# A change to a kernel

A Trainium2 kernel in raw Bass. Each change is traced through the code before it is run; then its result is given, and at the end why.

## The kernel

This version passes the check below. Parts that the changes do not touch are left out, as marked.

~~~python
import concourse.bass as bass
from concourse import mybir
from contextlib import ExitStack
import math
B, L, D = 4, 512, 512
P = 128
TB = L // P
NT = B * TB
DC = D // P
H, DN, DR, DV = 16, 128, 64, 128
QL, KVL = 384, 128
QC = QL // P
AW = QL + KVL + DR
# ... lines 14 to 17 left out
PSCALE = 4096.0
ROUND = 12582912.0
QMAX = 127.0
def decoder_layer(nc, x, fside, ctxw, w_qa, q_norm_w, w_qb, w_kva, kv_norm_w, w_kvb, w_o,
                  router_w, w1, w2, w3, rope_tab, out):
    fp32, fp16, bf16, u32 = mybir.dt.float32, mybir.dt.float16, mybir.dt.bfloat16, mybir.dt.uint32
    ALU, ACT, AX = mybir.AluOpType, mybir.ActivationFunctionType, mybir.AxisListType
    RMAX = bass.bass_isa.ReduceOp.max
    es = ExitStack()
    def sem(name):
        return es.enter_context(nc.semaphore(name))
    def at(t, off, n):
        return t[:, off:off + n] if isinstance(off, int) else t[:, bass.ds(off, n)]
    x1_dram = nc.dram_tensor("x_after_attention", (B, L, D), fp32, kind="Internal").ap()
    with es:
        ident16 = es.enter_context(nc.sbuf_tensor("ident16", [P, P], fp16))
# ... lines 34 to 36 left out
        scal = es.enter_context(nc.sbuf_tensor("scal", [P, 40], fp32))
        banks = [es.enter_context(nc.psum_tensor(f"bank{i}", [P, 512], fp32)) for i in range(8)]
        half = scal[:, 0:4]
        phalf = scal[:, 4:8]
        amax = scal[:, 8:13]
        amx = scal[:, 13:18]
        ainv = scal[:, 18:23]
        uk = scal[:, 23:24]
        sc_exp = scal[:, 24:25]
        sc_y = scal[:, 25:26]
        sc_kr = scal[:, 26:27]
# ... lines 48 to 53 stand in the diff
        def take(cols, dt=fp32):
            words = cols if dt in (fp32, u32) else (cols + 1) // 2
            a = arena[:, place[0]:place[0] + words]
            place[0] += words
            assert place[0] <= ARENA, place
            return a if dt == fp32 else a.bitcast(dt)
        WA = take(2 * DC * AW, fp16)
        WQ = take(2 * QC * H * DN, fp16)
        WR = take(2 * QC * H * DR, fp16)
        early_free = place[0]
# ... lines 64 to 84 stand in the diff
        CF = take(QL + KVL)
        CH = take(2 * (QL + KVL), fp16)
        KF = take(2 * DR)
        KN = take(3 * P, fp16)
        st6 = take(6)
        mv = take(2)
        small = take(32)
        NEGM, NB, SUM, RC = (small[:, 2 * k:2 * k + 2] for k in range(4))
        R4 = small[:, 8:10]
        rstd = small[:, 10:11]
# ... lines 95 to 114 stand in the diff
        normed = sem("normed")
        amax_done, amax_all, units = sem("amax_done"), sem("amax_all"), sem("units")
        wa_hi, wa_lo = sem("wa_hi"), sem("wa_lo")
        hw_hi, hw_lo = sem("hw_hi"), sem("hw_lo")
        hw_t, hw_teb, hw_tek = sem("hw_t"), sem("hw_teb"), sem("hw_tek")
        hw_q, hw_o = sem("hw_q"), sem("hw_o")
        hw_qh, hw_ql, hw_oh, hw_ol = sem("hw_qh"), sem("hw_ql"), sem("hw_oh"), sem("hw_ol")
        dve_set = sem("dve_set")
        xt_in, ln_stat, ln_agg, ln_var, ln_rstd, xn_made, xn_hi, xn_lo = (
            sem(n) for n in ("xt_in", "ln_stat", "ln_agg", "ln_var", "ln_rstd", "xn_made", "xn_hi", "xn_lo"))
        xn_t, xn_te, qa_mm, kv_mm, sq_done, sv_made, srq_made = (
            sem(n) for n in ("xn_t", "xn_te", "qa_mm", "kv_mm", "sq_done", "sv_made", "srq_made"))
# ... lines 127 to 135 left out
        y_mm, y_added, xa_in, xa_out = sem("y_mm"), sem("y_added"), sem("xa_in"), sem("xa_out")
        TRI = ((0, 0), (0, 1), (1, 0))
# ... lines 138 to 165 stand in the diff
            return QN[:, (h * 2 + hl) * L + tok:(h * 2 + hl) * L + tok + n]
        def qr(par, kind, tok, n):
            return QR[:, (par * 3 + kind) * L + tok:(par * 3 + kind) * L + tok + n]
        def pt(hp, hl, kt, q, n):
            o = ((hp * 2 + hl) * TB + kt) * L + q
            return PT[:, o:o + n]
# ... lines 172 to 193 left out
        XALL = arena[:, XALL_AT:XALL_AT + NT * D]
        place[0] = 0
        WF = [take(TB * D) for _ in range(2)]
        WC = [take(TB * INNER) for _ in range(2)]
        W1S = take(E * D)
        assert place[0] <= early_free
        W3S = take(E * D)
        W1B, W3B, W2B = (take(E * D, bf16) for _ in range(3))
        moe = place[0]
# ... lines 203 to 211 stand in the diff
        QXT = [take(DC * L, bf16) for _ in range(2)]
        QWT = [take(DC * L, bf16) for _ in range(2)]
# ... lines 214 to 216 left out
        RT = take(DC * E)
# ... lines 218 to 221 left out
        XM, WM = [t[:, 48:52] for t in sm], [t[:, 52:56] for t in sm]
# ... lines 223 to 225 left out
        place[0] = moe
# ... lines 227 to 260 left out
        def later_sync(sp):
            def load_weights(u, l, b, after=None):
                w, s, done = ((fside, WF, wf_in), (ctxw, WC, wc_in))[l]
                if after is not None:
                    sp.wait_ge(w_q, after * TB + TB)
                    sp.wait_ge(done, 32)
                sp.dma_start(s[u].rearrange("p (t n) -> p t n", t=TB),
                             w[b].rearrange("(t p) n -> p t n", p=P)).then_inc(done, 16)
            sp.wait_ge(qn_mm, 2 * NPAIR)
# ... lines 270 to 275 left out
            sp.wait_ge(y_added, NPAIR)
# ... lines 277 to 320 left out
        def later_act(act):
# ... lines 322 to 327 left out
            def quantised(r, l, u, kind):
                wid, li = LIN[l][0], layer_of(r, l, u)
                c = wid // P
                made, rounded, tr, te, dst = ((x_q, qx_r, x_t, x_te, QXT), (w_q, qw_r, w_t, w_te, QWT))[kind]
                stride = wid if kind == 0 else D
                rows = (NX[u] if l == 0 else AG[u]) if kind == 0 else HF[u]
# ... lines 334 to 378 left out
        def later_dve(dve):
# ... lines 380 to 387 left out
            def norm_batch(r, u):
                s = r * 2 + u
                X = at(XALL, batch_of(r, u) * TB * D, TB * D)
# ... lines 391 to 433 left out
            def quantise(r, l, u, kind):
                wid, li = LIN[l][0], layer_of(r, l, u)
                vlink = chain(v_own, r * 8 + (l * 4 + kind * 2 + u), 5)
                src = (NX[u] if l == 0 else AG[u]) if kind == 0 else (WF[u] if l == 0 else WC[u])
                dst, sc, made = ((src, XM[u], x_q), (HF[u], WM[u], w_q))[kind]
# ... lines 439 to 460 left out
            def outputs(r, l, u):
# ... lines 462 to 471 left out
                if l == 1:
                    dve.wait_ge(l_out, li * TB + TB)
                    X = at(XALL, batch_of(r, u) * TB * D, TB * D)
# ... lines 475 to 556 left out
        def later_pe(pe):
            def channels(r, l, u):
                wid, li = LIN[l][0], layer_of(r, l, u)
                W, src = (WF[u], NX[u]) if l == 0 else (WC[u], AG[u])
# ... lines 561 to 673 left out
            hidden_t(NT - 1)
            down(NT - 1)
# ... lines 676 to 720 stand in the diff
                load_xt(4 * b + 4)
                load_xt(4 * b + 5)
                load_xt(4 * b + 6)
                store_xa(b - 1)
                load_xa(b)
                load_xt(4 * b + 7)
            store_xa(2)
            load_xa(3)
            later_sync(sp)
        @block.gpsimd
        def _(pool):
            pool.memset(half, -0.5).then_inc(const_made, 1)
            pool.memset(phalf, 0.5).then_inc(const_made, 1)
            pool.memset(eone, math.e).then_inc(const_made, 1)
# ... lines 735 to 748 stand in the diff
            def prep_norm(n):
                pool.wait_ge(sv_made, n + 1)
                pool.tensor_tensor(srq, sv, half[:, 0:2], ALU.pow).then_inc(srq_pow, 1)
            def bias(G, g):
                pool.wait_ge(s_max, G + 1)
                pool.tensor_tensor(NB[:, g % 2:g % 2 + 1], NEGM[:, g % 2:g % 2 + 1], sc_exp, ALU.mult)\
                    .then_inc(s_bias, 1)
            def rope_sum(i):
                pool.wait_ge(r_rot, i + 1)
                pool.tensor_tensor(RT1, RT1, RT2, ALU.add).then_inc(r_sum, 1)
# ... lines 759 to 764 left out
            def pair(i, j, first=False, last=False, prep=None):
                for g in range(8):
# ... lines 767 to 772 left out
                    if prep is not None and j == 0:
                        if g == 0:
# ... lines 775 to 788 stand in the diff
            later_pool(pool)
# ... lines 790 to 797 stand in the diff
                    act.wait_ge(hw_lo, h - 1)
                    act.wait_ge(hw_t, 2 * h - 2)
                B3 = SB.rearrange("p (c h n) -> p c h n", c=QC, h=H)
# ... lines 801 to 841 stand in the diff
                act.wait_ge(kv_mm, n + 1)
                act.activation(square_out[:, QL:QL + KVL], banks[Y_BANK][:, 0:KVL], ACT.Square,
                               accum_out=ssq[:, 1:2]).then_inc(sq_done, 1)
            def prep_scale(n):
                act.wait_ge(srq_made, n + 1)
                if not (isinstance(n, int) and n == 0):
                    act.wait_ge(ch_lo, n)
                act.activation(CF[:, 0:QL], banks[P_BANK][:, 0:QL], ACT.Copy, scale=srq[:, 0:1])
                act.activation(CF[:, QL:QL + KVL], banks[Y_BANK][:, 0:KVL], ACT.Copy,
                               scale=srq[:, 1:2]).then_inc(cf_made, 1)
            def prep_cn(n, par, tile):
                act.wait_ge(ch_lo, n + 1)
                act.activation(part_cn(par, tile), CH.rearrange("p (l c) -> p l c", l=2)[:, :, QL:QL + KVL],
                               ACT.Copy).then_inc(cn_made, 1)
# ... lines 856 to 864 left out
            def pt_evac(i, g):
# ... lines 866 to 869 left out
                hp = (g >> 2) & 1
                dst = PT[:, hp * 4096:(hp + 1) * 4096].rearrange("p (l k q) -> p l k q", l=2, k=TB)
                src = bank16[T_BANK].rearrange("p (l k q) -> p l k q", l=2, k=TB)
                act.activation(dst[:, :, 0:k + 1, k * P:(k + 1) * P], src[:, :, 0:k + 1, :],
                               ACT.Copy).then_inc(pt_te, 1)
            def out_hi(Hd, gpar, slot):
                act.wait_ge(pv_mm, Hd + 1)
                act.activation(ot(gpar, 0, slot, 0, L), banks[O_BANK][:, :], ACT.Copy).then_inc(o_hi, 1)
            def qn_hi_(Hd, h):
                act.wait_ge(qn_mm, Hd + 1)
                act.activation(qn(h, 0, 0, L), banks[Q_BANK][:, :], ACT.Copy).then_inc(qn_hi, 1)
            def rope_hi(i):
# ... lines 882 to 886 left out
                act.activation(v[:, :, 0, :], RT1.rearrange("p (a d) -> p a d", d=DR), ACT.Copy).then_inc(r_hi, 1)
            def pair(i, j, first=False, last=False, prep=None):
                G = 8 * i
                for g in range(8):
# ... lines 891 to 904 left out
                    if prep is not None and j == 0:
                        if g == 0:
                            prep_hi(prep[0])
                        if g == 2:
                            prep_te(prep[0])
# ... lines 910 to 914 left out
                        pt_evac(i, g - 2)
                    elif not first:
# ... lines 917 to 928 stand in the diff
            out_hi(2 * NPAIR - 2, 1, GH - 2)
            pt_evac(NPAIR - 1, 6)
# ... lines 931 to 934 left out
        def _(dve):
            n_set = [0]
            def own(ins):
# ... lines 938 to 1018 stand in the diff
                dve.wait_ge(ln_agg, n + 1)
# ... lines 1020 to 1026 stand in the diff
            def prep_var(n):
                dve.wait_ge(sq_done, n + 1)
                dve.tensor_scalar(sv[:, 0:1], ssq[:, 0:1], ua2[:, 0:1], 1e-6, ALU.mult, ALU.add)
                dve.tensor_scalar(sv[:, 1:2], ssq[:, 1:2], ua2[:, 1:2], 1e-6, ALU.mult, ALU.add).then_inc(sv_made, 1)
            def prep_srq(n):
                dve.wait_ge(srq_pow, n + 1)
                dve.tensor_scalar(srq, srq, amx[:, 0:1], None, ALU.mult).then_inc(srq_made, 1)
            def prep_rope(n, tile):
# ... lines 1035 to 1043 left out
                dve.tensor_tensor(KF[:, DR + 32:DR + 64], ps[:, KVL:KVL + 32], sin1, ALU.mult).then_inc(kr_own, 1)
            def prep_rope_sum(n):
# ... lines 1046 to 1048 left out
                dve.tensor_scalar(KF[:, DR:2 * DR], KF[:, 0:DR], sc_kr, None, ALU.mult).then_inc(kr_own, 1)
                dve.wait_ge(kr_own, 4 * n + 3)
                dve.tensor_copy(KN[:, 0:DR], KF[:, DR:2 * DR])
                dve.tensor_copy(KN[:, P:P + DR], KF[:, DR:2 * DR])
                dve.tensor_copy(KN[:, 2 * P + DR:3 * P], KF[:, DR:2 * DR]).then_inc(kr_own, 1)
                dve.wait_ge(kr_own, 4 * n + 4)
                dve.tensor_tensor(KN[:, DR:P], KF[:, DR:2 * DR], KN[:, 0:DR], ALU.subtract).then_inc(kr_made, 1)
            def prep_split(n):
                dve.wait_ge(cf_made, n + 1)
                if not (isinstance(n, int) and n == 0):
                    dve.wait_ge(ct_t, n)
                    dve.wait_ge(cn_made, n)
# ... lines 1061 to 1072 stand in the diff
                dve.wait_ge(s_mm, G + 1)
                dve.tensor_reduce(NEGM[:, g % 2:g % 2 + 1], banks[S_BANKS[g % 2]][:, 0:n], AX.X, ALU.max,
                                  negate=True).then_inc(s_max, 1)
            def normalise(G, g):
                n, k = ((g & 3) + 1) * P, g % 2
                dve.wait_ge(s_exp, G + 1)
                dve.reciprocal(RC[:, k:k + 1], SUM[:, k:k + 1]).then_inc(s_rc, 1)
                dve.wait_ge(s_rc, G + 1)
                dve.tensor_scalar(R4[:, k:k + 1], RC[:, k:k + 1], PSCALE, None, ALU.mult).then_inc(s_r4, 1)
# ... lines 1082 to 1088 left out
                dve.scalar_tensor_tensor(out=lo, in0=p, scalar=R4[:, k:k + 1], in1=hi, op0=ALU.mult,
                                         op1=ALU.subtract).then_inc(s_lo, 1)
            def out_lo(Hd, gpar, slot):
                dve.wait_ge(o_hi, Hd + 1)
                dve.tensor_tensor(ot(gpar, 1, slot, 0, L), banks[O_BANK][:, :], ot(gpar, 0, slot, 0, L),
                                  ALU.subtract).then_inc(o_lo, 1)
            def qn_lo_(Hd, h):
                dve.wait_ge(qn_hi, Hd + 1)
                dve.tensor_tensor(qn(h, 1, 0, L), banks[Q_BANK][:, :], qn(h, 0, 0, L), ALU.subtract).then_inc(qn_lo, 1)
# ... lines 1098 to 1108 left out
            def rope_out_hi(i, par):
                dve.wait_ge(r_th, i + 1)
                dve.tensor_copy(QR[:, par * 1536:par * 1536 + 1024], bank16[R_BANK]).then_inc(r_teh, 1)
            def rope_out_lo(i, par):
                dve.wait_ge(r_tl, i + 1)
                dve.tensor_copy(QR[:, par * 1536 + 1024:(par + 1) * 1536],
                                bank16[Q_BANK][:, 0:L]).then_inc(r_tel, 1)
            def add_y(q):
                dve.wait_ge(y_mm, q + 1)
                dve.wait_ge(xa_in, 16 * (q >> 3) + 16)
# ... lines 1119 to 1121 left out
            def pair(i, j, first=False, last=False, prep=None):
                G = 8 * i
                for g in range(8):
# ... lines 1125 to 1148 left out
                    if prep is not None and j == 0:
                        if g == 0:
                            prep_xn(prep[0])
                        if g == 1:
                            prep_lo(prep[0])
# ... lines 1154 to 1159 left out
                            prep_split(prep[0])
                    if prep is not None and j == 1 and g == 1:
# ... lines 1162 to 1177 stand in the diff
            qn_lo_(0, 0)
            walk(dve, pair)
# ... lines 1180 to 1182 left out
            for q in range(NPAIR - 5, NPAIR):
                add_y(q)
# ... lines 1185 to 1227 stand in the diff
                for lo, wid, bank, done in ((0, QL, P_BANK, qa_mm), (QL, KVL + DR, Y_BANK, kv_mm)):
                    k = 0
                    for c in range(DC):
                        for a, b in TRI:
                            w = (b * DC + c) * AW + lo
                            last = pe.matmul(banks[bank][:, 0:wid], XNT[:, (a * DC + c) * P:(a * DC + c + 1) * P],
# ... lines 1234 to 1243 stand in the diff
                    pe.wait_ge(r_teh, i + 1)
                for a in range(3):
                    last = pe.transpose(bank16[R_BANK][:, a * P:(a + 1) * P], KN[:, a * P:(a + 1) * P],
                                        ident16[:, :])
                last.then_inc(kr_t, 1)
# ... lines 1249 to 1270 left out
            def rope_t_lo(i):
# ... lines 1272 to 1276 left out
                bank = bank16[Q_BANK]
# ... lines 1278 to 1293 left out
            def scores(i, j, g):
                h, k, bp = g >> 2, g & 3, (i >> 3) & 1
                n, bank = (k + 1) * P, banks[S_BANKS[g % 2]]
# ... lines 1297 to 1310 left out
                pe.matmul(bank[:, q:n], identb[:, :], maskb[:, :], start=False, stop=True).then_inc(s_mm, 1)
# ... lines 1312 to 1347 left out
            def pair(i, j, first=False, last=False, prep=None):
                for g in range(8):
# ... lines 1350 to 1377 left out
                            project(i - back, heads, prep if j == 0 else None)
                    if g >= 2:
# ... lines 1380 to 1393 stand in the diff
            rope_t_lo(0)
            nope_mm(0, 0)
# ... lines 1396 to 1403 left out
def rope_table():
# ... lines 1405 to 1411 left out
    scale = 0.1 * math.log(factor) + 1.0
# ... lines 1413 to 1434 left out
~~~

## The check

Each version is built for the chip and then run in the instruction-level simulator with its race detector on. The run must end, and the outputs must be finite and agree with the reference within bounds. A version can fail by a data race, a semaphore race, a deadlock, NaN or inf, wrong values, a read of memory that it has not written, or a refusal by the build. The simulator fills memory that was never written with NaN and refuses most reads of bytes that still belong to an earlier tile. The race detector takes semaphore waits and drains, with what follows from them, as order. Queue order serves between TensorE's matmuls and transposes, except in the row-tile case below; on another engine it does not order a compute instruction's write after an earlier compute instruction's read, whatever the distance. It also counts as data races, when nothing orders them, two engines on one PSUM bank and 32-partition quadrant, reads included; two matmuls from different row tiles of one tiling mode into one bank and quadrant; and two Pool instructions in which different Q7 cores both read or both write the same 16 partitions, the cores being counted from each operand's start partition. A wait on an engine's compute instruction covers its earlier compute instructions. Most reads of SBUF or PSUM bytes last written under another tensor's name are refused, padding included.

## Change 1, to the kernel above

~~~diff
--- before.py
+++ after.py
@@ -48,6 +48,8 @@
         ua2 = scal[:, 27:29]
         eone = scal[:, 29:30]
         zerof = scal[:, 30:31]
+        qnw, knw = scal[:, 34:37], scal[:, 37:38]
+        amaxq = scal[:, 31:34]
         ARENA = 52200
         arena = es.enter_context(nc.sbuf_tensor("arena", [P, ARENA], fp32))
         place = [0]
@@ -64,21 +66,25 @@
         WO = take(2 * H * D, fp16)
         ROPE = take(2 * TB * 2 * DR)
         fixed = place[0]
-        CT = take(2 * 2 * (QC + 1) * L, fp16)
-        CN = take(2 * 2 * TB * KVL, fp16)
-        KR = take(2 * 3 * L, fp16)
         OT = take(2 * 2 * GH * L, fp16)
+        CT_N, CN_N, KR_N = 2 * (QC + 1) * L, 2 * TB * KVL, 3 * L
+        ODD_AT = 2 * place[0]
+        take(CT_N + CN_N + KR_N, fp16)
+        RT1, RT2 = take(TB * 2 * DR), take(TB * 2 * DR)
+        PF = take(2 * L)
+        PH = take(2 * 2 * L, fp16)
         XA_AT = place[0]
         XA = take(TB * D)
+        RH = take(TB * 2 * 2 * DR, fp16)
+        PT = take(2 * 2 * TB * L, fp16)
+        prepared = place[0]
+        EVEN_AT = 2 * place[0]
+        take(CT_N + CN_N + KR_N, fp16)
+        arena16 = arena[:, :].bitcast(fp16)
         XT = take(D)
         QN = take(2 * 2 * L, fp16)
         QR = take(2 * 3 * L, fp16)
-        RT1, RT2 = take(TB * 2 * DR), take(TB * 2 * DR)
-        RH = take(TB * 2 * 2 * DR, fp16)
         RL = take(TB * 2 * DR, fp16)
-        PF = take(2 * L)
-        PH = take(2 * 2 * L, fp16)
-        PT = take(2 * 2 * TB * L, fp16)
         XN = take(D)
         XH = take(2 * D, fp16)
         XNT = take(2 * D, fp16)
@@ -95,20 +101,20 @@
         ssq, sv, srq = small[:, 12:14], small[:, 14:16], small[:, 16:18]
         veps = small[:, 18:19]
         carry = small[:, 19:20]
-        square_out = take(QL + KVL)
-        end_attn = place[0]
+        square_out = take(QL + KVL, fp16)
+        SO = arena[:, early_free:early_free + H * D]
         place[0] = fixed
-        SA = take(DC * AW)
         SB = take(QC * H * (DN + DR))
         SK = take(H * (DN + DV))
-        SO = take(H * D)
-        qnw, knw = take(QC), take(1)
         HB = take(2 * 2 * QC * DN, fp16)
         HK = take(2 * 2 * 2 * P, fp16)
+        assert place[0] <= XA_AT
+        place[0] = XA_AT + TB * D
+        SA = take(DC * AW)
         HO = take(2 * 2 * D, fp16)
-        HBT = take(2 * QC * P, fp16)
-        HKT = take(2 * 2 * P, fp16)
-        place[0] = end_attn
+        HBT = take(2 * 2 * QC * P, fp16)
+        HKT = take(2 * 2 * 2 * P, fp16)
+        assert place[0] <= prepared
         const_made = sem("const_made")
         tab_in = sem("tab_in")
         wa_in, wb_in, wk_in, wo_in, nw_in = (sem(n) for n in ("wa_in", "wb_in", "wk_in", "wo_in", "nw_in"))
@@ -138,28 +144,31 @@
         S_BANKS, T_BANK, O_BANK, Y_BANK, Q_BANK, R_BANK, P_BANK = (0, 1), 2, 3, 4, 5, 6, 7
         bank16 = [b_[:, :].bitcast(fp16) for b_ in banks]
         bankb = [b_[:, :].bitcast(bf16) for b_ in banks]
-        def part(t, rows, par, tile):
-            v = t.rearrange("p (g a q) -> p g a q", g=2, a=rows)
+        def place_of(par):
             if isinstance(par, int):
-                return v[:, par, :, tile * P:(tile + 1) * P]
-            return v[:, bass.ds(par, 1), :, bass.ds(tile * P, P)].rearrange("p g a q -> p (g a) q")
+                return ODD_AT if par else EVEN_AT
+            return ((par + 1) & 1) * (EVEN_AT - ODD_AT) + ODD_AT
+        def rows_of(par, first, n, rows, tile):
+            v = at(arena16, place_of(par) + first, n).rearrange("p (a q) -> p a q", a=rows)
+            return v[:, :, tile * P:(tile + 1) * P] if isinstance(tile, int) else v[:, :, bass.ds(tile * P, P)]
+        def part_ct(par, tile):
+            return rows_of(par, 0, CT_N, 2 * (QC + 1), tile)
         def part_cn(par, tile):
-            v = CN.rearrange("p (g l t c) -> p g l t c", g=2, l=2, t=TB)
-            if isinstance(par, int):
-                return v[:, par, :, tile, :]
-            return v[:, bass.ds(par, 1), :, bass.ds(tile, 1), :].rearrange("p g l t c -> p (g l) (t c)")
+            return rows_of(par, CT_N, CN_N, 2, tile)
+        def part_kr(par, tile):
+            return rows_of(par, CT_N + CN_N, KR_N, 3, tile)
         def ct(par, hl, chunk, tok, n):
-            return at(CT, par * (2 * 4 * L) + (hl * 4 + chunk) * L + tok, n)
+            return at(arena16, place_of(par) + ((hl * 4 + chunk) * L + tok), n)
         def cn(par, hl, tile):
-            return at(CN, par * (2 * TB * P) + (hl * TB + tile) * P, P)
+            return at(arena16, place_of(par) + (CT_N + (hl * TB + tile) * P), P)
         def kr(par, kind, tok, n):
-            return at(KR, par * (3 * L) + kind * L + tok, n)
+            return at(arena16, place_of(par) + (CT_N + CN_N + kind * L + tok), n)
         def wq(hl, chunk, head):
             return at(WQ, (hl * QC + chunk) * H * DN + head * DN, DN)
         def wr(hl, chunk, pair):
             return at(WR, (hl * QC + chunk) * H * DR + pair * 2 * DR, 2 * DR)
         def wo(hl, head):
-            return at(WO, (hl * H + head) * D, D)
+            return at(WO, head * (2 * D) + hl * D, D)
         def ot(gpar, hl, head, tok, n):
             return at(OT, gpar * (2 * GH * L) + head * L + (hl * GH) * L + tok, n)
         def qn(h, hl, tok, n):
@@ -203,9 +212,9 @@
         NX = [take(TB * D) for _ in range(2)]
         HF = [take(TB * D) for _ in range(2)]
         WSB = [take(D) for _ in range(1)]
-        ones = take(P)
         assert place[0] <= XALL_AT
         place[0] = XALL_AT + NT * D
+        ones = take(P)
         SG = [take(TB * INNER) for _ in range(2)]
         AG = [take(TB * INNER) for _ in range(2)]
         QX = [take(TB * D, bf16) for _ in range(2)]
@@ -676,45 +685,35 @@
         block = es.enter_context(nc.Block())
         @block.sync
         def _(sp):
+            def load_xa(b):
+                src = x[b] if isinstance(b, int) else x[bass.ds(b, 1)].rearrange("a l n -> (a l) n")
+                sp.dma_start(XA.rearrange("p (t n) -> p t n", t=TB),
+                             src.rearrange("(t p) n -> p t n", p=P)).then_inc(xa_in, 16)
             sp.dma_start(SA.rearrange("p (c n) -> p c n", c=DC)[:, :, 0:QL],
                          w_qa.rearrange("(c p) n -> p c n", p=P)).then_inc(wa_in, 16)
             sp.dma_start(SA.rearrange("p (c n) -> p c n", c=DC)[:, :, QL:AW],
                          w_kva.rearrange("(c p) n -> p c n", p=P)).then_inc(wa_in, 16)
+            load_xa(0)
             sp.dma_start(qnw, q_norm_w.rearrange("(c p) -> p c", p=P), allow_slow_non_contiguous=True).then_inc(nw_in, 16)
             sp.dma_start(knw, kv_norm_w.rearrange("(c p) -> p c", p=P), allow_slow_non_contiguous=True).then_inc(nw_in, 16)
             sp.dma_start(SK, w_kvb).then_inc(wk_in, 16)
+            sp.dma_start(ROPE, rope_tab).then_inc(tab_in, 16)
             sp.dma_start(SB.rearrange("p (c n) -> p c n", c=QC),
                          w_qb.rearrange("(c p) n -> p c n", p=P)).then_inc(wb_in, 16)
             sp.dma_start(SO.rearrange("p (h n) -> p h n", h=H),
                          w_o.rearrange("(h p) n -> p h n", p=P)).then_inc(wo_in, 16)
-            sp.dma_start(ROPE, rope_tab).then_inc(tab_in, 16)
             def load_xt(n):
-                if isinstance(n, int) and n == 0:
-                    sp.wait_ge(hw_lo, H)
-                    sp.wait_ge(hw_hi, H)
-                    sp.wait_ge(hw_ql, H)
-                    sp.wait_ge(hw_ol, H)
-                    sp.wait_ge(wa_lo, 1)
-                    sp.wait_ge(hw_o, H)
-                else:
+                if not (isinstance(n, int) and n == TB):
                     sp.wait_ge(xn_made, n)
                 xf = x.rearrange("b l n -> (b l) n")
                 src = xf[n * P:(n + 1) * P, :] if isinstance(n, int) else xf[bass.ds(n * P, P), :]
                 sp.dma_start(XT, src).then_inc(xt_in, 16)
-            def load_xa(b):
-                src = x[b] if isinstance(b, int) else x[bass.ds(b, 1)].rearrange("a l n -> (a l) n")
-                sp.dma_start(XA.rearrange("p (t n) -> p t n", t=TB),
-                             src.rearrange("(t p) n -> p t n", p=P)).then_inc(xa_in, 16)
             def store_xa(b):
                 sp.wait_ge(y_added, 8 * b + 8)
                 dst = x1_dram[b] if isinstance(b, int) else x1_dram[bass.ds(b, 1)].rearrange("a l n -> (a l) n")
                 sp.dma_start(dst.rearrange("(t p) n -> p t n", p=P),
                              XA.rearrange("p (t n) -> p t n", t=TB)).then_inc(xa_out, 16)
                 sp.wait_ge(xa_out, 16 * b + 16)
-            load_xt(0)
-            load_xa(0)
-            with sp.Fori(1, TB) as n:
-                load_xt(n)
             for d in range(4):
                 load_xt(TB + d)
             with sp.Fori(1, 3) as b:
@@ -735,14 +734,13 @@
             for t, fill in ((ident16, 1.0), (identb, 1.0), (identf, 1.0)):
                 pool.memset(t[:, :], 0.0).then_inc(const_made, 1)
             pool.memset(maskb[:, :], 0.0).then_inc(const_made, 1)
-            pool.wait_ge(const_made, 7)
+            pool.memset(KN[:, P + DR:2 * P + DR], 0.0).then_inc(const_made, 1)
+            pool.wait_ge(const_made, 8)
             for t in (ident16, identb, identf):
                 pool.affine_select(out=t[:, :], in_=t[:, :], compare_op=ALU.not_equal, fill=1.0, base=0,
                                    pattern=[[-1, P]], channel_multiplier=1).then_inc(const_made, 1)
             pool.affine_select(out=maskb[:, :], in_=maskb[:, :], compare_op=ALU.is_ge, fill=-1e30, base=0,
                                pattern=[[-1, P]], channel_multiplier=1).then_inc(const_made, 1)
-            pool.wait_ge(amax_done, 1)
-            pool.partition_all_reduce(amx, amax, P, RMAX).then_inc(amax_all, 1)
             def prep_rstd(n):
                 pool.wait_ge(ln_var, n + 1)
                 pool.tensor_tensor(rstd, veps, half[:, 0:1], ALU.pow).then_inc(ln_rstd, 1)
@@ -775,14 +773,15 @@
                             prep_rstd(prep[0])
                         if g == 4:
                             prep_norm(prep[0])
-            pool.wait_ge(hw_lo, H)
-            pool.wait_ge(hw_o, H)
-            pool.wait_ge(hw_ql, H)
-            pool.wait_ge(hw_ol, H)
-            pool.memset(KN[:, P + DR:2 * P + DR], 0.0).then_inc(const_made, 1)
+            prep_rstd(0)
+            pool.wait_ge(amax_done, 1)
+            pool.partition_all_reduce(amx[:, 0:3], amax[:, 0:3], P, RMAX).then_inc(amax_all, 1)
             for n in range(TB):
-                prep_rstd(n)
+                if n + 1 < TB:
+                    prep_rstd(n + 1)
                 prep_norm(n)
+            pool.wait_ge(amax_done, 2)
+            pool.partition_all_reduce(amx[:, 3:5], amax[:, 3:5], P, RMAX).then_inc(amax_all, 1)
             rope_sum(0)
             rope_split(0)
             walk(pool, pair)
@@ -790,8 +789,6 @@
         @block.scalar
         def _(act):
             act.preload_act_table_set("exp_and_others")
-            act.wait_ge(units, 1)
-            act.activation(WA[:, 0:DC * AW], SA, ACT.Copy, scale=ainv[:, 0:1]).then_inc(wa_hi, 1)
             def split_head(h, hp):
                 if not (isinstance(h, int) and h < 2):
                     act.wait_ge(hw_o, h - 1)
@@ -801,41 +798,47 @@
                 src = B3[:, :, h:h + 1, :] if isinstance(h, int) else B3[:, :, bass.ds(h, 1), :]
                 src = src.rearrange("p c a n -> p c (a n)")
                 act.activation(HB[:, hp * 768:hp * 768 + 384].rearrange("p (c n) -> p c n", c=QC),
-                               src[:, :, 0:DN], ACT.Copy, scale=ainv[:, 1:2])
+                               src[:, :, 0:DN], ACT.Copy, scale=ainv[:, 3:4])
                 R3 = WR[:, 0:QC * H * DR].rearrange("p (c n) -> p c n", c=QC)
                 dst = R3[:, :, h * DR:(h + 1) * DR] if isinstance(h, int) else R3[:, :, bass.ds(h * DR, DR)]
-                act.activation(dst, src[:, :, DN:DN + DR], ACT.Copy, scale=ainv[:, 1:2])
+                act.activation(dst, src[:, :, DN:DN + DR], ACT.Copy, scale=ainv[:, 3:4])
                 for kv in range(2):
                     act.activation(HK[:, hp * 512 + kv * 256:hp * 512 + kv * 256 + P],
-                                   at(SK, h * 256 + kv * P, P), ACT.Copy, scale=ainv[:, 2 + kv:3 + kv])
+                                   at(SK, h * 256 + kv * P, P), ACT.Copy, scale=ainv[:, 1 + kv:2 + kv])
                 act.activation(HO[:, hp * 1024:hp * 1024 + D], at(SO, h * D, D), ACT.Copy,
                                scale=ainv[:, 4:5]).then_inc(hw_hi, 1)
-            def head_products(h):
+            def transposed(h, hp):
                 act.wait_ge(hw_t, 2 * h + 2)
-                act.activation(HKT, bank16[1][:, 0:512], ACT.Copy).then_inc(hw_tek, 1)
+                act.activation(HKT[:, hp * 512:(hp + 1) * 512], bank16[1 + 4 * hp][:, 0:512], ACT.Copy).then_inc(hw_tek, 1)
+            def head_products(h, hp):
                 act.wait_ge(hw_q, h + 1)
                 q3 = WQ[:, 0:QC * H * DN].rearrange("p (c n) -> p c n", c=QC)
-                act.activation(q3[:, :, bass.ds(h * DN, DN)], banks[2][:, 0:384].rearrange("p (c n) -> p c n", c=QC),
+                act.activation(q3[:, :, bass.ds(h * DN, DN)], banks[2 + 4 * hp][:, 0:384].rearrange("p (c n) -> p c n", c=QC),
                                ACT.Copy).then_inc(hw_qh, 1)
                 act.wait_ge(hw_o, h + 1)
-                act.activation(at(WO, h * D, D), banks[3][:, :], ACT.Copy).then_inc(hw_oh, 1)
-            split_head(0, 0)
-            split_head(1, 1)
-            with act.Fori(0, H // 2 - 1) as hh:
-                for hp in range(2):
-                    head_products(hh * 2 + hp)
-                    split_head(hh * 2 + hp + 2, hp)
-            with act.Fori(H // 2 - 1, H // 2) as hh:
-                for hp in range(2):
-                    head_products(hh * 2 + hp)
+                act.activation(wo(0, h), banks[3 + 4 * hp][:, :], ACT.Copy).then_inc(hw_oh, 1)
+            def all_heads():
+                act.wait_ge(units, 2)
+                split_head(0, 0)
+                split_head(1, 1)
+                transposed(0, 0)
+                with act.Fori(0, H // 2 - 1) as hh:
+                    for hp in range(2):
+                        transposed(hh * 2 + (hp + 1), 1 - hp)
+                        head_products(hh * 2 + hp, hp)
+                        split_head(hh * 2 + (hp + 2), hp)
+                with act.Fori(H // 2 - 1, H // 2) as hh:
+                    transposed(hh * 2 + 1, 1)
+                    head_products(hh * 2, 0)
+                    head_products(hh * 2 + 1, 1)
             def prep_hi(n):
                 act.wait_ge(xn_made, n + 1)
                 if not (isinstance(n, int) and n == 0):
                     act.wait_ge(xn_t, n)
                 act.activation(XH[:, 0:D], XN, ACT.Copy).then_inc(xn_hi, 1)
-            def prep_te(n):
+            def prep_te(n, bank=P_BANK):
                 act.wait_ge(xn_t, n + 1)
-                act.activation(XNT, bank16[P_BANK][:, :], ACT.Copy).then_inc(xn_te, 1)
+                act.activation(XNT, bank16[bank][:, :], ACT.Copy).then_inc(xn_te, 1)
             def prep_squares(n):
                 act.wait_ge(qa_mm, n + 1)
                 act.activation(square_out[:, 0:QL], banks[P_BANK][:, 0:QL], ACT.Square, accum_out=ssq[:, 0:1])
@@ -917,12 +920,24 @@
                         pt_evac(i - 1, g + 6)
                     if g == 3 and not last:
                         rope_hi(i + 1)
+            prep_hi(0)
+            act.wait_ge(units, 1)
+            act.activation(WA[:, 0:DC * AW], SA, ACT.Copy, scale=ainv[:, 0:1]).then_inc(wa_hi, 1)
+            prep_te(0, T_BANK)
             for n in range(TB):
-                prep_hi(n)
-                prep_te(n)
+                if n + 1 < TB:
+                    prep_hi(n + 1)
                 prep_squares(n)
+                if n + 1 < TB:
+                    prep_te(n + 1, T_BANK)
                 prep_scale(n)
                 prep_cn(n, 0, n)
+                if n >= 1:
+                    act.wait_ge(wb_in, 16)
+                    act.wait_ge(nw_in, 32)
+                    w = SB[:, (n - 1) * 3072:n * 3072]
+                    act.activation(w, w, ACT.Copy, scale=qnw[:, n - 1:n]).then_inc(normed, 1)
+            all_heads()
             rope_hi(0)
             qn_hi_(0, 0)
             walk(act, pair)
@@ -938,81 +953,80 @@
                 n_set[0] += 1
                 ins.then_inc(dve_set, 1)
                 dve.wait_ge(dve_set, n_set[0])
-            dve.wait_ge(wa_in, 32)
-            dve.tensor_reduce(amax[:, 0:1], SA, AX.X, ALU.max, apply_absolute_value=True)
-            dve.wait_ge(nw_in, 32)
-            dve.wait_ge(wk_in, 16)
-            own(dve.tensor_scalar(SK, SK, knw, None, ALU.mult))
-            k3 = SK.rearrange("p (h n) -> p h n", h=H)
-            dve.tensor_reduce(amax[:, 2:3], k3[:, :, 0:DN], AX.XY, ALU.max, apply_absolute_value=True)
-            dve.tensor_reduce(amax[:, 3:4], k3[:, :, DN:DN + DV], AX.XY, ALU.max, apply_absolute_value=True)
-            dve.wait_ge(wb_in, 16)
-            for c in range(QC):
-                w = SB[:, c * 3072:(c + 1) * 3072]
-                last = dve.tensor_scalar(w, w, qnw[:, c:c + 1], None, ALU.mult)
-            own(last)
-            dve.tensor_reduce(amax[:, 1:2], SB, AX.X, ALU.max, apply_absolute_value=True)
-            dve.wait_ge(wo_in, 16)
-            dve.tensor_reduce(amax[:, 4:5], SO, AX.X, ALU.max, apply_absolute_value=True).then_inc(amax_done, 1)
-            dve.wait_ge(amax_all, 1)
-            own(dve.tensor_scalar(amx, amx, 1e-30, None, ALU.max))
-            own(dve.reciprocal(ainv, amx))
-            own(dve.tensor_tensor(uk, amx[:, 0:1], amx[:, 2:3], ALU.max))
-            own(dve.reciprocal(ainv[:, 2:3], uk))
-            own(dve.tensor_scalar(sc_exp, uk, amx[:, 1:2], 1.0 / math.sqrt(DN + DR), ALU.mult, ALU.mult))
-            own(dve.tensor_scalar(sc_y, amx[:, 3:4], amx[:, 4:5], 1.0 / PSCALE, ALU.mult, ALU.mult))
-            own(dve.tensor_scalar(sc_kr, ainv[:, 2:3], amx[:, 0:1], None, ALU.mult))
-            own(dve.tensor_scalar(ua2[:, 0:1], amx[:, 0:1], amx[:, 0:1], 1.0 / QL, ALU.mult, ALU.mult))
-            dve.tensor_scalar(ua2[:, 1:2], amx[:, 0:1], amx[:, 0:1], 1.0 / KVL, ALU.mult, ALU.mult)\
-                .then_inc(units, 1)
-            dve.wait_ge(units, 1)
-            dve.wait_ge(wa_hi, 1)
-            dve.scalar_tensor_tensor(out=WA[:, DC * AW:2 * DC * AW], in0=SA, scalar=ainv[:, 0:1],
-                                     in1=WA[:, 0:DC * AW], op0=ALU.mult, op1=ALU.subtract).then_inc(wa_lo, 1)
+            def units_of_latents():
+                dve.wait_ge(amax_all, 1)
+                own(dve.tensor_scalar(amx[:, 0:3], amx[:, 0:3], 1e-30, None, ALU.max))
+                own(dve.reciprocal(ainv[:, 0:3], amx[:, 0:3]))
+                own(dve.tensor_tensor(uk, amx[:, 0:1], amx[:, 1:2], ALU.max))
+                own(dve.reciprocal(ainv[:, 1:2], uk))
+                own(dve.tensor_scalar(sc_kr, ainv[:, 1:2], amx[:, 0:1], None, ALU.mult))
+                own(dve.tensor_scalar(ua2[:, 0:1], amx[:, 0:1], amx[:, 0:1], 1.0 / QL, ALU.mult, ALU.mult))
+                dve.tensor_scalar(ua2[:, 1:2], amx[:, 0:1], amx[:, 0:1], 1.0 / KVL, ALU.mult, ALU.mult)\
+                    .then_inc(units, 1)
+                dve.wait_ge(units, 1)
+                dve.wait_ge(wa_hi, 1)
+                dve.scalar_tensor_tensor(out=WA[:, DC * AW:2 * DC * AW], in0=SA, scalar=ainv[:, 0:1],
+                                         in1=WA[:, 0:DC * AW], op0=ALU.mult, op1=ALU.subtract).then_inc(wa_lo, 1)
+            def units_of_heads():
+                dve.wait_ge(amax_all, 2)
+                own(dve.tensor_scalar(amx[:, 3:5], amx[:, 3:5], 1e-30, None, ALU.max))
+                own(dve.reciprocal(ainv[:, 3:5], amx[:, 3:5]))
+                own(dve.tensor_scalar(sc_exp, uk, amx[:, 3:4], 1.0 / math.sqrt(DN + DR), ALU.mult, ALU.mult))
+                dve.tensor_scalar(sc_y, amx[:, 2:3], amx[:, 4:5], 1.0 / PSCALE, ALU.mult, ALU.mult).then_inc(units, 1)
             def split_head(h, hp):
                 dve.wait_ge(hw_hi, h + 1)
                 B3 = SB.rearrange("p (c h n) -> p c h n", c=QC, h=H)
                 src = B3[:, :, h:h + 1, :] if isinstance(h, int) else B3[:, :, bass.ds(h, 1), :]
                 src = src.rearrange("p c a n -> p c (a n)")
                 b2 = HB[:, hp * 768:(hp + 1) * 768].rearrange("p (l c n) -> p l c n", l=2, c=QC)
-                dve.scalar_tensor_tensor(out=b2[:, 1], in0=src[:, :, 0:DN], scalar=ainv[:, 1:2],
+                dve.scalar_tensor_tensor(out=b2[:, 1], in0=src[:, :, 0:DN], scalar=ainv[:, 3:4],
                                          in1=b2[:, 0], op0=ALU.mult, op1=ALU.subtract)
                 def r3(hl):
                     w = WR[:, hl * QC * H * DR:(hl + 1) * QC * H * DR].rearrange("p (c n) -> p c n", c=QC)
                     return w[:, :, h * DR:(h + 1) * DR] if isinstance(h, int) else w[:, :, bass.ds(h * DR, DR)]
-                dve.scalar_tensor_tensor(out=r3(1), in0=src[:, :, DN:DN + DR], scalar=ainv[:, 1:2],
+                dve.scalar_tensor_tensor(out=r3(1), in0=src[:, :, DN:DN + DR], scalar=ainv[:, 3:4],
                                          in1=r3(0), op0=ALU.mult, op1=ALU.subtract)
                 for kv in range(2):
                     o = hp * 512 + kv * 256
                     dve.scalar_tensor_tensor(out=HK[:, o + P:o + 2 * P], in0=at(SK, h * 256 + kv * P, P),
-                                             scalar=ainv[:, 2 + kv:3 + kv], in1=HK[:, o:o + P],
+                                             scalar=ainv[:, 1 + kv:2 + kv], in1=HK[:, o:o + P],
                                              op0=ALU.mult, op1=ALU.subtract)
                 o = hp * 1024
                 dve.scalar_tensor_tensor(out=HO[:, o + D:o + 2 * D], in0=at(SO, h * D, D), scalar=ainv[:, 4:5],
                                          in1=HO[:, o:o + D], op0=ALU.mult, op1=ALU.subtract).then_inc(hw_lo, 1)
-            def head_products(h):
+            def transposed(h, hp):
                 dve.wait_ge(hw_t, 2 * h + 1)
-                dve.tensor_copy(HBT, bank16[0][:, 0:768]).then_inc(hw_teb, 1)
+                dve.tensor_copy(HBT[:, hp * 768:(hp + 1) * 768], bank16[4 * hp][:, 0:768]).then_inc(hw_teb, 1)
+            def head_products(h, hp):
                 dve.wait_ge(hw_qh, h + 1)
                 q3 = WQ[:, 0:QC * H * DN].rearrange("p (c n) -> p c n", c=QC)
                 q3l = WQ[:, QC * H * DN:].rearrange("p (c n) -> p c n", c=QC)
-                dve.tensor_tensor(q3l[:, :, bass.ds(h * DN, DN)], banks[2][:, 0:384].rearrange("p (c n) -> p c n", c=QC),
+                dve.tensor_tensor(q3l[:, :, bass.ds(h * DN, DN)], banks[2 + 4 * hp][:, 0:384].rearrange("p (c n) -> p c n", c=QC),
                                   q3[:, :, bass.ds(h * DN, DN)], ALU.subtract).then_inc(hw_ql, 1)
                 dve.wait_ge(hw_oh, h + 1)
-                dve.tensor_tensor(at(WO, (H + h) * D, D), banks[3][:, :], at(WO, h * D, D),
-                                  ALU.subtract).then_inc(hw_ol, 1)
-            split_head(0, 0)
-            split_head(1, 1)
-            with dve.Fori(0, H // 2 - 1) as hh:
-                for hp in range(2):
-                    head_products(hh * 2 + hp)
-                    split_head(hh * 2 + hp + 2, hp)
-            with dve.Fori(H // 2 - 1, H // 2) as hh:
-                for hp in range(2):
-                    head_products(hh * 2 + hp)
+                dve.tensor_tensor(wo(1, h), banks[3 + 4 * hp][:, :], wo(0, h), ALU.subtract).then_inc(hw_ol, 1)
+            def all_heads():
+                units_of_heads()
+                split_head(0, 0)
+                split_head(1, 1)
+                transposed(0, 0)
+                with dve.Fori(0, H // 2 - 1) as hh:
+                    for hp in range(2):
+                        transposed(hh * 2 + (hp + 1), 1 - hp)
+                        head_products(hh * 2 + hp, hp)
+                        split_head(hh * 2 + (hp + 2), hp)
+                with dve.Fori(H // 2 - 1, H // 2) as hh:
+                    transposed(hh * 2 + 1, 1)
+                    head_products(hh * 2, 0)
+                    head_products(hh * 2 + 1, 1)
             def prep_ln(n):
-                dve.wait_ge(xt_in, 16 * n + 16)
-                dve.bn_stats(st6, XT).then_inc(ln_stat, 1)
+                if isinstance(n, int) and n < TB:
+                    dve.wait_ge(xa_in, 16)
+                    src = XA[:, n * D:(n + 1) * D]
+                else:
+                    dve.wait_ge(xt_in, 16 * (n - TB) + 16)
+                    src = XT
+                dve.bn_stats(st6, src).then_inc(ln_stat, 1)
                 dve.wait_ge(ln_stat, n + 1)
                 dve.memset(carry, 0.0)
                 dve.bn_aggr(mv, st6).then_inc(ln_agg, 1)
@@ -1020,7 +1034,8 @@
                 dve.tensor_scalar(veps, mv[:, 1:2], 1e-5, None, ALU.add).then_inc(ln_var, 1)
             def prep_xn(n):
                 dve.wait_ge(ln_rstd, n + 1)
-                dve.tensor_scalar(XN, XT, mv[:, 0:1], rstd, ALU.subtract, ALU.mult).then_inc(xn_made, 1)
+                src = XA[:, n * D:(n + 1) * D] if isinstance(n, int) and n < TB else XT
+                dve.tensor_scalar(XN, src, mv[:, 0:1], rstd, ALU.subtract, ALU.mult).then_inc(xn_made, 1)
             def prep_lo(n):
                 dve.wait_ge(xn_hi, n + 1)
                 dve.tensor_tensor(XH[:, D:2 * D], XN, XH[:, 0:D], ALU.subtract).then_inc(xn_lo, 1)
@@ -1061,12 +1076,12 @@
                 dve.tensor_copy(CH[:, 0:512], CF).then_inc(ch_hi, 1)
                 dve.wait_ge(ch_hi, n + 1)
                 dve.tensor_tensor(CH[:, 512:1024], CF, CH[:, 0:512], ALU.subtract).then_inc(ch_lo, 1)
-            def prep_out(n, par, tile):
+            def prep_out(n, par, tile, bank=P_BANK):
                 dve.wait_ge(ct_t, n + 1)
-                dve.tensor_copy(part(CT, 8, par, tile), bank16[P_BANK].rearrange("p (a q) -> p a q", a=8))\
+                dve.tensor_copy(part_ct(par, tile), bank16[bank].rearrange("p (a q) -> p a q", a=8))\
                     .then_inc(ct_te, 1)
                 dve.wait_ge(kr_t, n + 1)
-                dve.tensor_copy(part(KR, 3, par, tile), bank16[R_BANK][:, 0:3 * P].rearrange("p (a q) -> p a q", a=3))\
+                dve.tensor_copy(part_kr(par, tile), bank16[R_BANK][:, 0:3 * P].rearrange("p (a q) -> p a q", a=3))\
                     .then_inc(kr_te, 1)
             def row_max(G, g):
                 n = ((g & 3) + 1) * P
@@ -1162,16 +1177,42 @@
                         prep_out(*prep)
                     if (j, g) in ADD and started(i - ADD[j, g]):
                         add_y(i - ADD[j, g])
+            def largest(dst, src):
+                return dve.tensor_reduce(dst, src, AX.X, ALU.max, apply_absolute_value=True)
+            dve.wait_ge(wa_in, 32)
+            largest(amax[:, 0:1], SA)
+            prep_ln(0)
+            prep_xn(0)
+            prep_lo(0)
+            dve.wait_ge(nw_in, 32)
+            dve.wait_ge(wk_in, 16)
+            own(dve.tensor_scalar(SK, SK, knw, None, ALU.mult))
+            k3 = SK.rearrange("p (h n) -> p h n", h=H)
+            dve.tensor_reduce(amax[:, 1:2], k3[:, :, 0:DN], AX.XY, ALU.max, apply_absolute_value=True)
+            dve.tensor_reduce(amax[:, 2:3], k3[:, :, DN:DN + DV], AX.XY, ALU.max, apply_absolute_value=True)\
+                .then_inc(amax_done, 1)
+            units_of_latents()
+            dve.wait_ge(tab_in, 16)
             for n in range(TB):
-                prep_ln(n)
-                prep_xn(n)
-                prep_lo(n)
+                if n + 1 < TB:
+                    prep_ln(n + 1)
+                    prep_xn(n + 1)
+                    prep_lo(n + 1)
                 prep_var(n)
                 prep_rope(n, n)
                 prep_srq(n)
                 prep_rope_sum(n)
                 prep_split(n)
-                prep_out(n, 0, n)
+                prep_out(n, 0, n, O_BANK)
+                if n >= 2:
+                    dve.wait_ge(normed, n - 1)
+                    largest(amaxq[:, n - 2:n - 1], SB[:, (n - 2) * 3072:(n - 1) * 3072])
+            dve.wait_ge(normed, QC)
+            own(largest(amaxq[:, 2:3], SB[:, 2 * 3072:3 * 3072]))
+            dve.tensor_reduce(amax[:, 3:4], amaxq, AX.X, ALU.max)
+            dve.wait_ge(wo_in, 16)
+            largest(amax[:, 4:5], SO).then_inc(amax_done, 1)
+            all_heads()
             rotate(0)
             rope_out_hi(0, 0)
             rope_out_lo(0, 0)
@@ -1185,43 +1226,53 @@
             later_dve(dve)
         @block.tensor
         def _(pe):
-            pe.wait_ge(const_made, 11)
-            def head_weights(h, hp):
+            pe.wait_ge(const_made, 12)
+            def transpose_head(h, hp):
                 pe.wait_ge(hw_lo, h + 1)
-                if not (isinstance(h, int) and h == 0):
-                    pe.wait_ge(hw_teb, h)
-                    pe.wait_ge(hw_tek, h)
+                if not (isinstance(h, int) and h < 2):
+                    pe.wait_ge(hw_teb, h - 1)
+                    pe.wait_ge(hw_tek, h - 1)
                 for a in range(6):
-                    last = pe.transpose(bank16[0][:, a * P:(a + 1) * P],
+                    last = pe.transpose(bank16[4 * hp][:, a * P:(a + 1) * P],
                                         HB[:, hp * 768 + a * P:hp * 768 + (a + 1) * P], ident16[:, :])
                 last.then_inc(hw_t, 1)
                 for a in range(4):
-                    last = pe.transpose(bank16[1][:, a * P:(a + 1) * P],
+                    last = pe.transpose(bank16[1 + 4 * hp][:, a * P:(a + 1) * P],
                                         HK[:, hp * 512 + a * P:hp * 512 + (a + 1) * P], ident16[:, :])
                 last.then_inc(hw_t, 1)
+            def multiply_head(h, hp):
                 pe.wait_ge(hw_teb, h + 1)
                 pe.wait_ge(hw_tek, h + 1)
-                if not (isinstance(h, int) and h == 0):
-                    pe.wait_ge(hw_ql, h)
-                    pe.wait_ge(hw_ol, h)
+                if not (isinstance(h, int) and h < 2):
+                    pe.wait_ge(hw_ql, h - 1)
+                    pe.wait_ge(hw_ol, h - 1)
+                bt, kt = HBT[:, hp * 768:(hp + 1) * 768], HKT[:, hp * 512:(hp + 1) * 512]
                 for r in range(QC):
                     for n, (a, b) in enumerate(TRI):
-                        last = pe.matmul(banks[2][:, r * P:(r + 1) * P], HBT[:, (a * QC + r) * P:(a * QC + r + 1) * P],
-                                         HKT[:, b * P:(b + 1) * P], start=(n == 0), stop=(n == 2))
+                        last = pe.matmul(banks[2 + 4 * hp][:, r * P:(r + 1) * P], bt[:, (a * QC + r) * P:(a * QC + r + 1) * P],
+                                         kt[:, b * P:(b + 1) * P], start=(n == 0), stop=(n == 2))
                 last.then_inc(hw_q, 1)
                 for n, (a, b) in enumerate(TRI):
-                    last = pe.matmul(banks[3][:, :], HKT[:, (2 + a) * P:(3 + a) * P],
+                    last = pe.matmul(banks[3 + 4 * hp][:, :], kt[:, (2 + a) * P:(3 + a) * P],
                                      HO[:, (hp * 2 + b) * D:(hp * 2 + b + 1) * D], start=(n == 0), stop=(n == 2))
                 last.then_inc(hw_o, 1)
-            for h in range(2):
-                head_weights(h, h)
-            with pe.Fori(1, H // 2) as hh:
-                for hp in range(2):
-                    head_weights(hh * 2 + hp, hp)
-            def prep_t(n):
+            def all_heads():
+                transpose_head(0, 0)
+                for h in range(2):
+                    transpose_head(h + 1, 1 - h)
+                    multiply_head(h, h)
+                with pe.Fori(1, H // 2 - 1) as hh:
+                    for hp in range(2):
+                        transpose_head(hh * 2 + (hp + 1), 1 - hp)
+                        multiply_head(hh * 2 + hp, hp)
+                with pe.Fori(H // 2 - 1, H // 2) as hh:
+                    transpose_head(hh * 2 + 1, 1)
+                    multiply_head(hh * 2, 0)
+                    multiply_head(hh * 2 + 1, 1)
+            def prep_t(n, bank=P_BANK):
                 pe.wait_ge(xn_lo, n + 1)
                 for a in range(8):
-                    last = pe.transpose(bank16[P_BANK][:, a * P:(a + 1) * P], XH[:, a * P:(a + 1) * P], ident16[:, :])
+                    last = pe.transpose(bank16[bank][:, a * P:(a + 1) * P], XH[:, a * P:(a + 1) * P], ident16[:, :])
                 last.then_inc(xn_t, 1)
             def prep_mm(n):
                 pe.wait_ge(xn_te, n + 1)
@@ -1234,10 +1285,10 @@
                                              WA[:, w:w + wid], start=(k == 0), stop=(k == 3 * DC - 1))
                             k += 1
                     last.then_inc(done, 1)
-            def prep_t2(n, i=None):
+            def prep_t2(n, i=None, bank=P_BANK):
                 pe.wait_ge(ch_lo, n + 1)
                 for a in range(8):
-                    last = pe.transpose(bank16[P_BANK][:, a * P:(a + 1) * P], CH[:, a * P:(a + 1) * P], ident16[:, :])
+                    last = pe.transpose(bank16[bank][:, a * P:(a + 1) * P], CH[:, a * P:(a + 1) * P], ident16[:, :])
                 last.then_inc(ct_t, 1)
                 pe.wait_ge(kr_made, n + 1)
                 if i is not None:
@@ -1380,14 +1431,19 @@
                         probs_t(i, g - 2)
                     elif not first:
                         probs_t(i - 1, g + 6)
+            prep_t(0, T_BANK)
+            pe.wait_ge(wa_lo, 1)
+            prep_mm(0)
             for n in range(TB):
+                if n + 1 < TB:
+                    prep_t(n + 1, T_BANK)
                 if n:
                     pe.wait_ge(ct_te, n)
-                prep_t(n)
-                if n:
                     pe.wait_ge(kr_te, n)
-                prep_mm(n)
-                prep_t2(n)
+                prep_t2(n, None, O_BANK)
+                if n + 1 < TB:
+                    prep_mm(n + 1)
+            all_heads()
             pe.wait_ge(kr_te, TB)
             rope_mm(0)
             rope_t_hi(0)
~~~

### Trace

1. Hunks in order.
 - scal gains qnw, knw and amaxq in columns 31 to 37.
 - The arena is re-laid: an ODD and an EVEN block for ct/cn/kr, RT/PF/PH/RH/PT moved, SO placed over WO, SA/HO/HBT/HKT placed after XA, square_out made fp16.
 - part/ct/cn/kr/wo get new addressing, and `ones` moves.
 - sync: load_xa(0) moves early, and the first four load_xt and their hw waits go.
 - Pool: the KN memset moves early, and the all_reduce splits in two.
 - ACT, DVE and PE: preparation of batch 0 runs before the heads. Its banks are T_BANK (2) and O_BANK (3) beside P, Y, R.
 - The heads alternate between banks 0..3 and 4..7.

2. Space, in words. WA 2304, WQ 6144, WR 3072 give early_free 11520. WO 8192 and ROPE 1024 give fixed 20736. OT is 1024*GH, ODD 3328, RT 1024, PF 1024, PH 1024, so XA_AT = 27136 + 1024*GH. The startup side is SB 9216 + SK 4096 + HB 768 + HK 512, ending at 35328. GH is not printed; the first assert holds from GH = 8, where both are 35328. Then SA begins at 37376 and HKT ends at 41984; XA 2048, RH 512, PT 4096 put `prepared` also at 41984. The arena ends near 51816, below 52200 by 384 words (1536 bytes per partition): EVEN to 45312, XT 512, QN 1024, QR 1536, RL 256, XN/XH/XNT/CF/CH 2560, KF 128, KN 192, 40, square_out 256 = 51816. The sum closes. XALL_AT, E and INNER are left out, so the `ones` hunk cannot be added up.

3. Does SO over WO lose data? SO head h is words h*512..h*512+511 from early_free. `wo` places head h at fp16 h*1024, which is the same words. The write follows `act.wait_ge(hw_o, h + 1)`, and PE reaches that after hw_lo h+1, when both splits have read SO. It closes.

4. Addressing. par 0 gives ((0+1)&1)=1, EVEN; par 1 gives ODD. cn(hl, tile) is hl*512+tile*128, and rows_of with a=2, q=512 gives the same. CT has 8 rows and KR has 3, both of 512. These match the writers.

5. Scales. amax columns are 0 = SA, 1 = k, 2 = v, 3 = q_b, 4 = o. uk = max(0,1), ainv[1] = 1/uk, HK uses 1+kv, HB uses 3, HO uses 4, sc_exp = uk*amx3, sc_y = amx2*amx4. These are consistent. ACT waits `units, 2`, and DVE got there after normed 3, wk_in and wo_in. square_out in fp16 holds squares of sums with |w| at most 1 on normalised x, hundreds to a few thousand in ordinary data; it is never read, and the Trainium skill's page on ScalarE activation tables says that the accumulator adds the fp32 results.

6. const_made: 3 + 3 + 1 + 1 = 8 memsets, then 4 selects, 12. `pe.wait_ge(const_made, 12)` fits.

7. Preparation, n=0. DVE prep_xn(0), behind prep_ln(0), waits ln_rstd 1 (Pool prep_rstd(0), issued first). prep_lo(0) waits xn_hi 1 (ACT prep_hi(0)). PE prep_t(0) then waits for wa_lo 1; ACT makes wa_hi after units 1; DVE makes wa_lo. No cycle. Loop n=0: DVE prep_lo(1) needs xn_hi 2, and ACT needs xn_t 1, which is done. PE prep_t(1) rewrites bank 2 after xn_te 1, which prep_mm(0) waited for. ACT prep_te(1) rewrites XNT after kv_mm 1. PE prep_t2(0) waits ch_lo 1, which covers prep_scale(0)'s reads of banks 7 and 4 before prep_mm(1). CH is rewritten after ct_t 1 and cn_made 1. XN: prep_lo(n) reads it, and the DVE wait on ln_agg n+2 covers that read before prep_xn(n+1).
 Middle n=2: normed 1 frees SB block 0 for `largest`. Last n=3: block 1 with normed 2, then normed 3 for block 2.

8. XT: load_xt(4) needs no wait, because XT at 45312 has no startup alias. load_xt(5) waits xn_made 5, and prep_ln(4) waits xt_in 16. It closes.

9. Heads. PE order is T0 T1 M0 T2 M1, then hh=1: T3 M2 T4 M3, up to hh=6: T13 M12 T14 M13, then T15 M14 M15. T(2) waits hw_lo 3; ACT and DVE split head 2 after products(0), which needs only M0. No cycle. HBT/HKT half hp is rewritten after hw_t of T(h), issued behind M(h-2). M(h) waits hw_ql h-1 and hw_ol h-1, so head h-2 has left its banks. The first uses: T0 waits hw_lo 1, which follows every preparation read of banks 2, 3, 4, 6, 7. Inside the loop the order is complete.

10. Who orders the end of the head loop against what PE issues next? M15 has hp=1 and writes banks 2+4 = 6 and 3+4 = 7. Its readers are ACT, `banks[2 + 4 * hp][:, 0:384]` after hw_q 16, then DVE after hw_qh 16; then bank 7 likewise. PE's last waits on these readers are M15's own, `hw_ql` and `hw_ol` at 14. It never waits for 16. The next PE lines are `pe.wait_ge(kr_te, TB)` and `rope_mm(0)`. kr_te reached 4 before the heads began, so it orders nothing here.

11. Which bank does rope_mm write? Its body lies in left-out lines. Printed signs: R_BANK is 6, rope_out_hi reads bank 6, and prep_t2 waits `r_teh` before putting KN there, so bank 6 carries the rope path. In the steady loop 0/1 hold scores, 2 probabilities, 3 O, 4 y, 5 the nope projection, 7 preparation. A [128, 4*128] fp32 rope projection fills one bank, and 6 fits. In the old order heads used banks 0..3 and the whole preparation stood between them and rope_mm(0), so no head wait was needed in it.

12. Consequence: PE issues the rope matmuls right behind M15, while ACT is still copying bank 6 for hw_qh 16 and DVE subtracts from it for hw_ql 16. The PSUM page of the Trainium skill says a TensorE write and a ScalarE or VectorE access of one bank and quadrant at once is a collision that the hardware does not arbitrate. With WQ's last head read from that bank, nothing printed orders the write after the reads. Banks 2 and 3 of M14 are equally unguarded (hw_ql 15 not waited). Only banks 0, 1, 4, 5 are free by M15's hw_teb/hw_tek 16.

13. Remaining aliases after the heads: rotate(0) writes RT1 at 32256 (with GH = 8) over SK. DVE passed hw_oh 16, which follows all reads. PF, PT and OT writers on ACT passed hw_o 16, and PH's on DVE passed hw_oh 16. nope_mm(0,0) reads WQ's low half, but rope_t_hi depends on the rotation that DVE does after its heads, so it is probably ordered. These hold.

14. Weighing: layout, scales, counts and the pipelines close. The one open place is rope_mm(0) on bank 6 against ACT's and DVE's reads of head 15. The race detector would report it on any schedule, since no semaphore links them. The reservation is the unprinted body of rope_mm, which could use another bank or hold a wait. The forecast is a data race on a PSUM bank.

Verdict before the run: it fails with a data race (chance of passing: 30 in 100).

### Result

The version failed with a data race.

~~~text
PsumBankConflict: PSUM bank conflict (core 0): Activation READ(bank6) and the earlier PE WRITE(bank6) both use PSUM bank 6, partitions 0-31, and nothing orders them: the earlier instruction is PE instruction #540 and engine Activation is only synchronized with PE instructions through #521.
Prior Instruction I-6083 :  PE Matmult out=[dt.float32@bank6_set+128:[[512, 128], [1, 128]]] in=[dt.float16@arena_set+18944:[[104400, 128], [1, 128]], dt.float16@arena_set+85120:[[104400, 128], [1, 128]]] start_tensor_calc=False stop_tensor_calc=False tile_size=(128, 128) tile_position=(0, 0) 
Current Instruction I-973 : ACT Activation wait:S[hw_q]>=16 out=[dt.float16@arena_set+6528:[[104400, 128], [2048, 3], [1, 128]]] in=[dt.float32@bank6_set:[[512, 128], [1, 384]], 0, 1, 0] func=ActivationFunctionType.Copy  update:S[hw_qh]++1
~~~

## Trying a fix

Step 12 found this fault. Prior PE instruction #540 is a matmul that rewrites bank 6 from column 128 after M15; current I-973 is ACT's head-15 copy, waiting `hw_q` 16, and Activation is synchronized with PE only through #521.

~~~diff
--- before.py
+++ after.py
@@ -1446,4 +1446,6 @@
             all_heads()
             pe.wait_ge(kr_te, TB)
+            pe.wait_ge(hw_ql, H)
+            pe.wait_ge(hw_ol, H)
             rope_mm(0)
             rope_t_hi(0)
~~~

`hw_ql` 16 follows ACT's copy through `hw_qh` 16 and DVE's subtraction from bank 6; `hw_ol` 16 does the same for bank 7, and both cover head 14 in banks 2 and 3. ACT and DVE reach these counts from M15 alone, so no cycle arises and exactly H increments exist. The remaining risk is that attention and the later layers reuse the re-laid arena under left-out waits, which the first run never reached. Chance of passing: 84 in 100.

The patched version passed the check.

The run confirms the forecast: both waits are met and nothing that the first race hid failed, though the patched version was not run on a chip. The patch cures the fault. Since DVE issues `hw_ol` 16 after its bank 6 read, that wait alone would have ordered all four banks. Given up is any overlap of `rope_mm(0)` with head 15's evacuation of bank 7; `hw_ql` 16 already covers bank 3, which DVE read for head 14 earlier, so with it kept the `hw_ol` wait could stand later, before the next writer of bank 7 and the first reader of head 15 in `WO`.

## Why change 1 failed

The rule is that of the check and of the PSUM page of the Trainium skill: accesses of one bank and quadrant by two engines, reads included, need an order between them; here they are a TensorE write and ScalarE's read. Before the change the heads used banks 0 to 3, and `load_xt(0)` waited for `hw_ql` and `hw_ol` at H ahead of the preparation that preceded `rope_mm(0)`.

A chip would be harmed (not run). By the code the product can be overwritten before it is copied to `WQ`, and by that page the access is not arbitrated.

The trace in hindsight. The trace's forecast was right: step 10 decided it, with waits at 14 where 16 was needed, and step 12 named the bank and the ACT reader. The space sum of step 2 recounts to 51816 words, and the `const_made` count of step 6 to 12.

Step 11 inferred the bank from printed signs because the body of `rope_mm` is left out; the message settles that doubt. The blamed matmul's operand at fp16 offset 18944 is 16896 + 2048, which is `wr(0, 2, 0)`. Its operand 85120 = 83968 + 1024 + 128 also fits GH = 8, which step 2 left open.

Step 13's "probably ordered" rested on left-out lines; the patched version's waits stand before `nope_mm(0, 0)` too and order its read of WQ. Step 12's "equally unguarded" goes too far for banks 2 and 3. No head wait of PE covers them at the exit, but in the bank plan of step 11 they next take the transposed probabilities and the attention output. Both need probabilities that DVE makes after its heads, though the PE waits for them stand in left-out lines. No message names those banks.

To carry over. When a phase is moved directly in front of another, or its work is spread over more PSUM banks, check that the next TensorE writer of each bank is ordered, by its own waits or through others, after the readers of the phase's last trips, since waits that lag two trips leave those reads open at the exit.
